# A change to a kernel

A Trainium2 kernel in Tile. Each change is traced through the code before it is run; then its result is given, and at the end why.

## The inputs

The reference program's inputs, by name, type and shape:

~~~text
x: float32 [16, 1024, 256]
adj: int32 [1024, 1024]
L0_gnn_mlp1_w: float32 [256, 512]
L0_gnn_mlp1_b: float32 [512]
L0_gnn_mlp2_w: float32 [512, 256]
L0_gnn_mlp2_b: float32 [256]
L0_gnn_W_fc: float32 [512, 512]
L0_gnn_a_fc: float32 [1024, 1]
L0_gnn_W_hand: float32 [256, 256]
L0_gnn_a_hand: float32 [512, 1]
L1_gnn_W: float32 [256, 256]
L1_gnn_a: float32 [512, 1]
~~~

## The kernel

This version passes the check below. Parts that the changes do not touch are left out, as marked.

~~~python
from contextlib import ExitStack
import concourse.bass as bass
import concourse.tile as tile
from concourse import mybir
from concourse._compat import with_exitstack
from concourse.masks import make_identity
F32 = mybir.dt.float32
BF16 = mybir.dt.bfloat16
I32 = mybir.dt.int32
U8 = mybir.dt.uint8
AF = mybir.ActivationFunctionType
OP = mybir.AluOpType
AX = mybir.AxisListType
PSUM = bass.MemoryType.PSUM
P = 128
HALF = 512
BIG = 1.0e30
EPS = 1e-5
SLOPE_A = 0.2
SLOPE_B = 0.01
from functools import partial
# ... lines 22 to 25 left out
def fast_path(ctx: ExitStack, tc: tile.TileContext, alarm, x, adj, w1, b1, w2, b2, w_fc, a_fc,
              w_hand, a_hand, w_l1, a_l1, out):
    nc = tc.nc
    NB, N, F = x.shape
    H = w1.shape[1]
    NT = N // P
    FC = F // P
    HC = H // P
    NH = N // HALF
    TH = HALF // P
    R = H + 2
    K = H + 1
    const = ctx.enter_context(tc.tile_pool(name="const", bufs=1))
    big = ctx.enter_context(tc.tile_pool(name="big", bufs=1))
    work = ctx.enter_context(tc.tile_pool(name="work", bufs=2))
    small = ctx.enter_context(tc.tile_pool(name="small", bufs=3))
    psum = ctx.enter_context(tc.tile_pool(name="psum", bufs=1, space=PSUM))
    dram = ctx.enter_context(tc.tile_pool(name="dram", bufs=1, space=bass.MemoryType.DRAM))
    def mm_psum(name):
        return psum.tile([P, HALF], F32, tag="mm", name=name, bufs=4)
    def tr_psum(name):
        return psum.tile([P, HALF], F32, tag="tr", name=name, bufs=2)
    def bc_psum(name):
        return psum.tile([P, NH * HALF], F32, tag="bc", name=name, bufs=1)
    def load_x(b, name):
        xt = big.tile([P, NT, F], F32, tag="x", name=f"{name}_{b}", bufs=3)
        nc.sync.dma_start(xt, x[b].rearrange("(t p) f -> p t f", p=P))
        return xt
    x_first = load_x(0, "xn")
    ident = const.tile([P, P], F32, name="ident")
    make_identity(nc, ident)
    ident16 = const.tile([P, P], BF16, name="ident16")
    nc.vector.tensor_copy(ident16, ident)
# ... lines 59 to 64 left out
    nc.gpsimd.affine_select(out=upto, in_=upto, pattern=[[1, P]], compare_op=OP.is_ge, fill=0.0,
                            base=0, channel_multiplier=-1)
    after = const.tile([P, P], F32, name="after")
    nc.vector.tensor_scalar(after, upto, -1.0, 1.0, op0=OP.mult, op1=OP.add)
    w1_sb = const.tile([P, FC, H], F32, name="w1_sb")
    nc.sync.dma_start(w1_sb, w1.rearrange("(c p) h -> p c h", p=P))
    b1_sb = const.tile([P, HC], F32, name="b1_sb")
    nc.sync.dma_start(b1_sb, b1.rearrange("(c p) -> p c", p=P))
    b2_sb = const.tile([P, FC], F32, name="b2_sb")
# ... lines 74 to 76 left out
    def attention_weight(src, vec, kc, fo, parts, name):
        per = fo // parts
        extra = 2 // parts
        lo = 0 if parts == 2 else extra
        t = const.tile([P, kc, parts, per + extra], F32, name=name)
        for g in range(parts):
            nc.sync.dma_start(
                t[:, :, g, lo:lo + per],
# ... lines 85 to 87 left out
        for s in range(2):
            col = t[:, :, s, per] if parts == 2 else t[:, :, 0, s]
            for c in range(kc):
                acc = small.tile([P, 2], F32, tag="wacc", name="wacc")
                for g in range(parts):
                    junk = work.tile([P, HALF], F32, tag="e1", name="wjunk")
                    nc.vector.scalar_tensor_tensor(
                        junk[:, :per], t[:, c, g, lo:lo + per], 1.0,
                        a_bc[:, s, g * per:(g + 1) * per], op0=OP.mult, op1=OP.mult,
# ... lines 97 to 102 left out
    wfc_sb = attention_weight(w_fc, a_fc, HC, H, 2, "wfc_sb")
    w2_sb = const.tile([P, HC, F], F32, name="w2_sb")
    nc.sync.dma_start(w2_sb, w2.rearrange("(c p) o -> p c o", p=P))
    wh_sb = attention_weight(w_hand, a_hand, FC, F, 1, "wh_sb")
    wl_sb = attention_weight(w_l1, a_l1, FC, F, 1, "wl_sb")
    ones = const.tile([P, 1], F32, name="ones")
    nc.vector.memset(ones, 1.0)
    b2_less = const.tile([P, FC], F32, name="b2_less")
    for c in range(FC):
        ps = tr_psum(f"b2_ps_{c}")
        for kc in range(HC):
            nc.tensor.matmul(ps[:, 0:1], lhsT=w2_sb[:, kc, c * P:(c + 1) * P], rhs=ones,
                             start=(kc == 0), stop=(kc == HC - 1))
# ... lines 116 to 119 left out
    zero = work.tile([1, K], F32, tag="carry", name="zero", bufs=2)
# ... lines 121 to 128 left out
    def build_masks(t):
        a_t = work.tile([P, N], I32, tag="rows", name=f"adj_{t}")
        nc.sync.dma_start(a_t, adj[t * P:(t + 1) * P, :])
        valid = work.tile([P, N], BF16, tag="e1", name=f"valid_{t}")
# ... lines 133 to 136 left out
        nc.vector.tensor_scalar(low[:, 1:2], low[:, 1:2], 0.5, None, op0=OP.subtract)
# ... lines 138 to 142 left out
        pt = psum.tile([P, NT, P], BF16, tag="tr", name=f"mask_ps_{t}", bufs=2)
        for j in range(NT):
            nc.tensor.transpose(pt[:, j, :], valid[:, j * P:(j + 1) * P], ident16)
        nc.scalar.copy(edge[:, :, t * P:(t + 1) * P], pt)
    table = []
    scatter_steps = []
    PAIR = 2 * P
    NQ = N // PAIR
    ATT = 8
    def at(lo, hi, steps):
        for i, step in enumerate(steps):
            table.append((lo + (hi - lo) * i / len(steps), len(table), step))
    def wait_for(later, earlier, reason):
        tc.add_manual_dep(later.ins, earlier.ins.name,
                          mybir.DependencyInfo(mybir.DependencyClass.Sync,
                                               mybir.DependencyReason.DATA), reason=reason)
    def cols(t2d, first=0, n=None):
        n = t2d.shape[1] if n is None else n
        return [t2d[:, first + u:first + u + 1] for u in range(n)]
    def row_broadcast(dst, col):
        for u in range(len(col)):
            nc.tensor.transpose(dst[:, u * P:(u + 1) * P], col[u].to_broadcast([P, P]), ident)
    class Norm:
# ... lines 166 to 171 stand in the diff
                                     name=f"mv{self.name}")
                self.rstd = small.tile([P, NT], F32, tag="rstd", name=f"rstd{self.name}")
            st = small.tile([P, nc.vector.BN_STATS_DIM], F32, tag="stats", name="stats")
            nc.vector.bn_stats(st, self.get_x()[:, t, :])
            nc.vector.bn_aggr(self.mv[:, t, :], st)
        def root(self, h):
# ... lines 178 to 203 stand in the diff
        return range(h * TH, (h + 1) * TH)
    class Masked:
        def __init__(self, get_hT, w_sb, slope, b, which):
            self.get_hT, self.w_sb, self.slope, self.name = get_hT, w_sb, slope, f"{which}_{b}"
            self.hm = None
            self.att = {}
            self.out = {}
        def project(self, t):
            if self.hm is None:
                self.hm = big.tile([P, NT, 2 + F + 1], F32, tag="hm", name=f"hm{self.name}",
                                   bufs=2)
                nc.gpsimd.memset(self.hm[:, :, 2 + F:], 1.0)
            ps = mm_psum(f"p{self.name}_{t}")
            hT = self.get_hT()
            for c in range(FC):
                nc.tensor.matmul(ps[:, :2 + F], lhsT=hT[:, c, t * P:(t + 1) * P],
                                 rhs=self.w_sb[:, c, 0, :], start=(c == 0), stop=(c == FC - 1))
            nc.scalar.copy(self.hm[:, t, :2 + F], ps[:, :2 + F])
        def extremes(self):
            f2 = self.hm[:, :, 1]
            self.ext = small.tile([P, 2], F32, tag="ext", name=f"ext{self.name}")
            nc.vector.tensor_reduce(self.ext[:, 0:1], f2, AX.X, OP.max)
            nc.vector.tensor_reduce(self.ext[:, 1:2], f2, AX.X, OP.min)
        def vectors(self):
# ... lines 228 to 236 left out
            nc.vector.tensor_scalar(top[:, 2:3], top[:, 0:1], slope - 1.0, None, op0=OP.mult)
            nc.vector.tensor_scalar(top[:, 3:4], top[:, 0:1], -slope, None, op0=OP.mult)
            nc.vector.scalar_tensor_tensor(trouble[:, 1:2], top[:, 0:1], top[:, 1:2],
                                           trouble[:, 1:2], op0=OP.subtract, op1=OP.max)
            self.qwd = qwd = small.tile([P, 3, NT], F32, tag="qwd", name=f"qwd{self.name}")
            nc.scalar.activation(qwd[:, 0, :], g, AF.Exp, scale=slope - 1.0)
            nc.scalar.activation(qwd[:, 1, :], f2, AF.Exp, bias=top[:, 2:3], scale=1.0 - slope)
            nc.scalar.activation(qwd[:, 2, :], f2, AF.Exp, bias=top[:, 3:4], scale=slope)
            nc.vector.tensor_scalar_max(qwd[:, 1, :], qwd[:, 1, :], W_MIN)
            nc.vector.tensor_scalar_max(qwd[:, 2, :], qwd[:, 2, :], D_MIN)
        def row(self):
            rows_ps = bc_psum(f"rowsps{self.name}")
            row_broadcast(rows_ps, cols(self.qwd[:, 0, :]))
            self.rows = work.tile([P, N], F32, tag="rows", name=f"rows{self.name}")
            nc.scalar.copy(self.rows, rows_ps)
        def scale(self, j):
            nc.scalar.activation(self.hm[:, j, 2:], self.hm[:, j, 2:], AF.Copy,
                                 scale=self.qwd[:, 2, j:j + 1])
        def weight(self, q, j):
            a_t = big.tile([P, PAIR], F32, tag="att", name=f"att{self.name}_{q}_{j}", bufs=ATT)
            nc.vector.scalar_tensor_tensor(a_t, self.rows[:, q * PAIR:(q + 1) * PAIR],
                                           self.qwd[:, 1, j:j + 1],
                                           edge[:, j, q * PAIR:(q + 1) * PAIR], op0=OP.max,
                                           op1=OP.mult)
            self.att[q, j] = a_t
        def product(self, q, j):
            for t in (2 * q, 2 * q + 1):
                if j == 0:
                    self.out[t] = mm_psum(f"o{self.name}_{t}")
                nc.tensor.matmul(self.out[t][:, :F + 1],
                                 lhsT=self.att[q, j][:, (t % 2) * P:(t % 2 + 1) * P],
                                 rhs=self.hm[:, j, 2:], start=(j == 0), stop=(j == NT - 1))
    class Gnn0(Masked):
        def finish(self, t, o_nat):
            ps, name = self.out[t], f"{self.name}_{t}"
            rec = small.tile([P, 1], F32, tag="rec1", name=f"rec{name}")
            nc.vector.reciprocal(rec, ps[:, F:F + 1])
            e = self.e = work.tile([P, F], F32, tag="e2", name=f"e{name}")
            nc.vector.tensor_scalar(e, ps[:, :F], rec, 0.0, op0=OP.mult, op1=OP.min)
            pos = work.tile([P, F], F32, tag="e1", name=f"pos{name}")
            nc.scalar.activation(pos, ps[:, :F], AF.Relu, scale=rec)
            nc.scalar.activation(e, e, AF.Exp)
            nc.scalar.activation(e, e, AF.Exp, bias=neg1)
            nc.gpsimd.tensor_add(pos, pos, o_nat[:, t, :])
            nc.gpsimd.tensor_add(e, e, pos)
            self.out[t] = e
        def update(self, t, xt):
# ... lines 284 to 296 stand in the diff
    class Dense:
        def __init__(self, b):
            self.b = b
            self.resT = self.h_nat = self.oT = self.o_nat = None
            self.hps = {}
            self.writers, self.readers = [], []
            self.parts = {}
            self.got = {}
        def mlp1(self, h, c, hT):
            if self.resT is None:
                self.resT = big.tile([P, HC, N], F32, tag="resT", name=f"resT_{self.b}", bufs=2)
            ps = mm_psum(f"m1_{self.b}_{h}_{c}")
            for kc in range(FC):
                nc.tensor.matmul(ps, lhsT=w1_sb[:, kc, c * P:(c + 1) * P],
                                 rhs=hT[:, kc, h * HALF:(h + 1) * HALF],
                                 start=(kc == 0), stop=(kc == FC - 1))
            nc.scalar.activation(self.resT[:, c, h * HALF:(h + 1) * HALF], ps, AF.Relu,
                                 bias=b1_sb[:, c:c + 1])
        def project(self, t, g):
            if self.h_nat is None:
                self.h_nat = big.tile([P, NT, 2, F + 1], F32, tag="seq", name=f"hnat_{self.b}",
                                      bufs=2)
                self.fs = small.tile([P, 2, NT], F32, tag="fs", name=f"fs_{self.b}")
            ps = mm_psum(f"h_{self.b}_{t}_{g}")
            for kc in range(HC):
                nc.tensor.matmul(ps[:, :F + 1], lhsT=self.resT[:, kc, t * P:(t + 1) * P],
                                 rhs=wfc_sb[:, kc, g, :], start=(kc == 0), stop=(kc == HC - 1))
# ... lines 324 to 327 left out
        def row(self):
# ... lines 329 to 334 left out
            self.r2 = work.tile([P, N], F32, tag="rows", name=f"r2_{b}")
# ... lines 336 to 340 left out
            nc.vector.tensor_scalar(self.top[:, 1:2], self.top[:, 0:1], -1.0, None, op0=OP.mult)
            nc.vector.tensor_scalar(self.top[:, 2:3], self.top[:, 0:1], -SLOPE_A, None,
                                    op0=OP.mult)
            self.ranks = small.tile([P, 3, NT], F32, tag="rank", name=f"rank_{b}")
            nc.gpsimd.memset(self.ranks[:, 0, :], 0.0)
            self.place = small.tile([P, NT], I32, tag="place", name=f"place_{b}")
        def rank(self, t):
            r2, rank = self.r2, self.ranks
            s = self.fs[:, 1, t:t + 1]
            junk = work.tile([P, N], U8, tag="junk", name=f"junk_{self.b}_{t}", bufs=1)
            if t:
                nc.vector.tensor_scalar(junk[:, :t * P], r2[:, :t * P], s, None, op0=OP.is_le,
                                        op1=OP.add, accum_out=rank[:, 0, t:t + 1])
            nc.vector.tensor_scalar(junk[:, t * P:], r2[:, t * P:], s, None, op0=OP.is_lt,
                                    op1=OP.add, accum_out=rank[:, 1, t:t + 1])
            nc.vector.scalar_tensor_tensor(junk[:, t * P:(t + 1) * P], r2[:, t * P:(t + 1) * P], s,
                                           after, op0=OP.is_equal, op1=OP.mult,
                                           accum_out=rank[:, 2, t:t + 1])
            nc.vector.scalar_tensor_tensor(self.place[:, t:t + 1], rank[:, 0, t:t + 1],
                                           rank[:, 1, t:t + 1], rank[:, 2, t:t + 1], op0=OP.add,
                                           op1=OP.add)
        def scatter(self, t):
# ... lines 363 to 366 left out
            if self.b >= 2:
                for reader in dense[self.b - 2].readers:
                    wait_for(made, reader, "the buffer is read")
            for other in self.writers:
                tc.declare_no_dep(made.ins, other.ins, query=mybir.DependencyQuery.ANY_SYNC,
                                  reason="distinct rows")
            self.writers.append(made)
        def query(self):
# ... lines 375 to 377 left out
            nc.scalar.activation(self.q, self.q, AF.Exp, scale=SLOPE_A - 1.0)
            self.signs = small.tile([P, NT], F32, tag="signs", name=f"signs_{self.b}")
        def sign(self, t):
            junk = work.tile([P, N], mybir.dt.int8, tag="junk2", name=f"junk2_{self.b}_{t}",
# ... lines 382 to 384 left out
        def count(self):
            self.k = k = small.tile([P, 2, NT], I32, tag="k", name=f"k_{self.b}")
            nc.vector.tensor_scalar(k[:, 0, :], self.signs, -0.5, N / 2, op0=OP.mult, op1=OP.add)
            nc.vector.tensor_scalar(k[:, 1, :], k[:, 0, :], 3, None, op0=OP.arith_shift_right)
        def read_sorted(self):
            self.xs = big.tile([P, NT, R], F32, tag="seq", name=f"xs_{self.b}", bufs=2)
            rows = sorted_d[self.b % 2].rearrange("(p r) f -> p r f", p=P)
            for h in range(2):
                reader = nc.sync.dma_start(self.xs[:, half(h)], rows[:, half(h)])
# ... lines 394 to 396 left out
        def sums_begin(self):
# ... lines 398 to 400 left out
            self.all_t = work.tile([P, K], F32, tag="part", name=f"all_{b}")
            nc.gpsimd.memset(self.tt[:, 0, :], 0.0)
        def sums_weights(self, h):
            f2 = self.xs[:, half(h), K]
            nc.scalar.activation(self.bd[:, 1, half(h)], f2, AF.Exp, bias=self.top[:, 2:3],
                                 scale=SLOPE_A)
            nc.scalar.activation(self.bd[:, 0, half(h)], f2, AF.Exp, bias=self.top[:, 1:2],
                                 scale=1.0)
        def sum_before(self, r):
            xs, bd, tt = self.xs, self.bd, self.tt
            if r == 0:
                nc.vector.tensor_scalar(tt[:, 1, :], xs[:, 0, :K], bd[:, 1, 0:1], None, op0=OP.mult)
            else:
                nc.vector.scalar_tensor_tensor(tt[:, r + 1, :] if r + 1 < NT else self.all_t,
                                               xs[:, r, :K], bd[:, 1, r:r + 1], tt[:, r, :],
                                               op0=OP.mult, op1=OP.add)
        def write_before(self):
            nc.sync.dma_start(fine_d[self.b % 2][:N, :K].rearrange("(p r) f -> p r f", p=P),
                              self.tt)
        def sum_behind(self, r):
            xs, bd = self.xs, self.bd
            if r == NT - 1:
                nc.vector.tensor_scalar(xs[:, r, :K], xs[:, r, :K], bd[:, 0, r:r + 1], None,
                                        op0=OP.mult)
            else:
                nc.vector.scalar_tensor_tensor(xs[:, r, :K], xs[:, r, :K], bd[:, 0, r:r + 1],
                                               xs[:, r + 1, :K], op0=OP.mult, op1=OP.add)
        def write_behind(self):
            nc.sync.dma_start(fine_d[self.b % 2][:N, K:].rearrange("(p r) f -> p r f", p=P),
                              self.xs[:, :, :K])
        def carry(self, s):
            lhsT, total = ((upto, self.all_t), (after, self.xs[:, 0, :]))[s]
            carry = work.tile([P, K], F32, tag="carry", name=f"carry_{self.b}_{s}", bufs=2)
            for lo, n in ((0, F + 1), (F + 1, F)):
                ps = mm_psum(f"carry_{self.b}_{s}_{lo}")
                nc.tensor.matmul(ps[:, :n], lhsT=lhsT, rhs=total[:, lo:lo + n], start=True,
                                 stop=True)
                nc.scalar.copy(carry[:, lo:lo + n], ps[:, :n])
            coarse = coarse_d[self.b % 2]
            nc.sync.dma_start(coarse[:P, K:] if s else coarse[1:P + 1, :K], carry)
        def gather(self, h, coarse, u):
            if h not in self.got:
                self.got[h] = big.tile([P, TH, 2 * K], F32, tag="seq", name=f"got_{self.b}_{h}",
                                       bufs=2)
            t = h * TH + u
# ... lines 446 to 450 left out
        def share(self, h):
            got = self.got[h]
            qh = self.q[:, h * TH:(h + 1) * TH]
            self.den = den = small.tile([P, 2, TH], F32, tag="den", name=f"den_{self.b}_{h}")
# ... lines 455 to 458 left out
        def mean(self, h, u):
            got, den, name = self.got[h], self.den, f"{self.b}_{h}_{u}"
            part = work.tile([P, K], F32, tag="part", name=f"part_{name}")
            nc.scalar.activation(part, got[:, u, :K], AF.Copy, scale=den[:, 1, u:u + 1])
            hp = self.hps[h, u] = work.tile([P, K], F32, tag="hp", name=f"hp_{name}", bufs=TH)
            nc.vector.scalar_tensor_tensor(hp, got[:, u, K:], den[:, 0, u:u + 1], part,
                                           op0=OP.mult, op1=OP.add)
        def merge(self, h, c):
            ps = tr_psum(f"hpT_{self.b}_{h}_{c}")
            lo = c * P + (c >= HC // 2)
            for u in range(TH):
                nc.tensor.transpose(ps[:, u * P:(u + 1) * P], self.hps[h, u][:, lo:lo + P], ident)
            e = work.tile([P, HALF], F32, tag="e2", name=f"e_{self.b}_{h}_{c}")
# ... lines 472 to 475 left out
        def merge_end(self, h, c):
            ps, e = self.parts.pop((h, c))
            dst = self.resT[:, c, h * HALF:(h + 1) * HALF]
            nc.vector.scalar_tensor_tensor(e, ps, 0.0, e, op0=OP.max, op1=OP.add)
            nc.gpsimd.tensor_add(dst, dst, e)
        def mlp2(self, h, c):
            if self.oT is None:
                self.oT = big.tile([P, FC, N], F32, tag="hT", name=f"oT_{self.b}", bufs=2)
            ps = mm_psum(f"m2_{self.b}_{h}_{c}")
            for kc in range(HC):
                nc.tensor.matmul(ps, lhsT=w2_sb[:, kc, c * P:(c + 1) * P],
                                 rhs=self.resT[:, kc, h * HALF:(h + 1) * HALF],
                                 start=(kc == 0), stop=(kc == HC - 1))
            nc.scalar.activation(self.oT[:, c, h * HALF:(h + 1) * HALF], ps, AF.Relu,
                                 bias=b2_less[:, c:c + 1])
        def natural(self, q):
            if self.o_nat is None:
                self.o_nat = big.tile([P, NT, F], F32, tag="onat", name=f"onat_{self.b}", bufs=1)
            ps = tr_psum(f"on_{self.b}_{q}")
            for u in range(2):
                for c in range(FC):
                    t = 2 * q + u
                    nc.tensor.transpose(ps[:, u * F + c * P:u * F + (c + 1) * P],
# ... lines 499 to 505 stand in the diff
    def load_first(b):
        xn[b] = load_x(b, "xn")
    def load_again(b):
        xs[b] = load_x(b, "x")
    for b in range(NB):
        dense[b] = Dense(b)
        norm1[b] = Norm(lambda b=b: xn[b], b, 0)
        norm2[b] = Norm(lambda b=b: xs[b], b, 1)
        gnn0[b] = Gnn0(lambda b=b: dense[b].oT, wh_sb, SLOPE_A, b, "a")
        gnn1[b] = Gnn1(lambda b=b: norm2[b].hT, wl_sb, SLOPE_B, b, "b")
    def each(f, *ranges):
        out = [()]
        for r in ranges:
            out = [o + (i,) for o in out for i in r]
# ... lines 520 to 574 stand in the diff
        m, n = gnn0[b], norm2[b]
        at(t0 + 1.9, t0 + 1.9, [m.vectors])
        at(t0 + 6, t0 + 6, [m.row])
        at(t0 + 6.5, t0 + 12, each(m.scale, range(NT)))
        weights(m, 0, t0 + 8, t0 + 13)
        at(t0 + 3, t0 + 3, [partial(load_again, b)])
        at(t0 + 4, t0 + 15, each(dense[b].natural, range(NT // 2)))
        at(t0 + 17, t0 + 45, each(m.product, range(NQ), range(NT)))
        for q in range(1, NQ):
            weights(m, q, t0 + 11.5 + 7 * q, t0 + 18 + 7 * q)
        for t in range(NT):
            lo = t0 + 24.2 + 7 * (t // 2) + 0.6 * (t % 2)
            at(lo, lo, [lambda t=t: m.finish(t, dense[b].o_nat)])
            at(lo + 3.6, lo + 3.6, [lambda t=t: m.update(t, xs[b])])
            at(lo + 7, lo + 7, [partial(n.stats, t)])
        for h in range(NH):
# ... lines 591 to 629 stand in the diff
        masked_first(base, b)
        second_norm(base, b)
        masked_second(base + PERIOD, b)
        if b + 1 < NB:
            dense_begin(base, b + 1)
# ... lines 635 to 645 stand in the diff
    with tc.manual_schedule(engines={engine.PE, engine.DVE, engine.Activation, engine.SP}):
        for _, _, step in sorted(table, key=lambda entry: entry[:2]):
            traced = nc.cur_bb.bb.instructions
            n = len(traced)
            step()
            is_scatter = getattr(step, "func", None) in scatter_steps
            for ins in traced[n:]:
                if ins.engine != engine.Pool:
                    continue
                before = [] if last is None else [last]
                if is_scatter:
                    scatters.append(ins)
                else:
                    before, scatters, last = before + scatters, [], ins
                for other in before:
                    tc.add_manual_dep(ins, other.name,
                                      mybir.DependencyInfo(mybir.DependencyClass.NoSync,
                                                           mybir.DependencyReason.DATA),
                                      reason="order of GpSimd")
    nc.vector.tensor_scalar(trouble[:, 1:2], trouble[:, 1:2], SPREAD, None, op0=OP.is_gt)
    nc.vector.tensor_max(trouble[:, 0:1], trouble[:, 0:1], trouble[:, 1:2])
    all_ps = tr_psum("all_ps")
    row_broadcast(all_ps[:, :P], [trouble[:, 0:1]])
# ... lines 669 to 671 left out
def general_path(ctx: ExitStack, tc: tile.TileContext, x, adj, w1, b1, w2, b2, w_fc, a_fc,
                  w_hand, a_hand, w_l1, a_l1, out):
    nc = tc.nc
    NB, N, F = x.shape
    H = w1.shape[1]
    NT = N // P
    FC = F // P
    HC = H // P
    NH = N // HALF
    TH = HALF // P
    const = ctx.enter_context(tc.tile_pool(name="const", bufs=1))
    big = ctx.enter_context(tc.tile_pool(name="big", bufs=1))
    work = ctx.enter_context(tc.tile_pool(name="work", bufs=2))
    small = ctx.enter_context(tc.tile_pool(name="small", bufs=3))
    psum = ctx.enter_context(tc.tile_pool(name="psum", bufs=1, space=PSUM))
    def mm_psum(name):
        return psum.tile([P, HALF], F32, tag="mm", name=name, bufs=4)
    def tr_psum(name):
        return psum.tile([P, HALF], F32, tag="tr", name=name, bufs=2)
    def bc_psum(name):
        return psum.tile([P, NH, HALF], F32, tag="bc", name=name, bufs=1)
    def load_x(b):
        xt = big.tile([P, NT, F], F32, tag="x", name=f"x_{b}", bufs=2)
        nc.sync.dma_start(xt, x[b].rearrange("(t p) f -> p t f", p=P))
        return xt
    x_next = load_x(0)
    ident = const.tile([P, P], F32, name="ident")
    make_identity(nc, ident)
    ident16 = const.tile([P, P], BF16, name="ident16")
    nc.vector.tensor_copy(ident16, ident)
# ... lines 702 to 707 left out
    w1_sb = const.tile([P, FC, H], F32, name="w1_sb")
    nc.sync.dma_start(w1_sb, w1.rearrange("(c p) h -> p c h", p=P))
    b1_sb = const.tile([P, HC], F32, name="b1_sb")
    nc.sync.dma_start(b1_sb, b1.rearrange("(c p) -> p c", p=P))
    b2_sb = const.tile([P, FC], F32, name="b2_sb")
# ... lines 713 to 715 left out
    def attention_weight(src, vec, kc, fo, parts, first, name):
# ... lines 717 to 724 left out
        for s in range(2):
            col = t[:, :, s, 0] if parts == 2 else t[:, :, 0, s]
            for c in range(kc):
                acc = small.tile([P, 2], F32, tag="wacc", name="wacc")
                for g in range(parts):
                    junk = work.tile([P, HALF], F32, tag="w", name="wjunk")
                    nc.vector.scalar_tensor_tensor(
                        junk[:, :per], t[:, c, g, first:], 1.0,
                        a_bc[:, s, g * per:(g + 1) * per], op0=OP.mult, op1=OP.mult,
# ... lines 734 to 739 left out
    wfc_sb = attention_weight(w_fc, a_fc, HC, H, 2, 1, "wfc_sb")
    w2_sb = const.tile([P, HC, F], F32, name="w2_sb")
    nc.sync.dma_start(w2_sb, w2.rearrange("(c p) o -> p c o", p=P))
    wh_sb = attention_weight(w_hand, a_hand, FC, F, 1, 2, "wh_sb")
    wl_sb = attention_weight(w_l1, a_l1, FC, F, 1, 2, "wl_sb")
# ... lines 745 to 747 left out
    def build_masks(t):
        for h in range(NH):
            a_t = work.tile([P, HALF], I32, tag="w", name="adj_t")
            nc.sync.dma_start(a_t, adj[t * P:(t + 1) * P, h * HALF:(h + 1) * HALF])
            for k, cmp in enumerate((OP.is_gt, OP.not_equal)):
                nc.vector.tensor_scalar(valid[k][:, t, h * HALF:(h + 1) * HALF], a_t, 0.0, None,
                                        op0=cmp)
        for k in range(2):
            some = small.tile([P, 1], F32, tag="some", name="some")
            nc.vector.tensor_reduce(some, valid[k][:, t, :], AX.X, OP.max)
            nc.vector.tensor_scalar(empty[k][:, t:t + 1], some, 1.0, BIG, op0=OP.subtract,
                                    op1=OP.mult)
            miss = work.tile([P, N], BF16, tag="e1", name="miss")
            nc.vector.tensor_scalar(miss, valid[k][:, t, :], 0.0, some, op0=OP.is_equal,
                                    op1=OP.mult)
            pt = psum.tile([P, NT, P], BF16, tag="tr", name="mask_ps", bufs=2)
# ... lines 764 to 766 left out
    def norm_transpose(xt, b, which):
        stats = small.tile([P, NT, nc.vector.BN_STATS_DIM], F32, tag="stats", name="stats")
        mv = small.tile([P, NT, nc.vector.BN_AGGR_DIM], F32, tag="mv", name="mv")
        for t in range(NT):
            nc.vector.bn_stats(stats[:, t, :], xt[:, t, :])
            nc.vector.bn_aggr(mv[:, t, :], stats[:, t, :])
        rstd = small.tile([P, NT], F32, tag="rstd", name="rstd")
        nc.gpsimd.tensor_scalar_add(rstd, mv[:, :, 1], EPS)
        nc.gpsimd.tensor_tensor(rstd, rstd, power, OP.pow)
        hT = big.tile([P, FC, N], F32, tag="hT", name=f"hT{which}_{b}", bufs=2)
        for h in range(NH):
            ps = [tr_psum(f"nt{which}_{b}_{h}_{c}") for c in range(FC)]
            for u in range(TH):
                t = h * TH + u
                hn = work.tile([P, F], F32, tag="hn", name=f"hn{which}_{b}_{t}")
                nc.vector.tensor_scalar(hn, xt[:, t, :], mv[:, t, 0:1], rstd[:, t:t + 1],
                                        op0=OP.subtract, op1=OP.mult)
                for c in range(FC):
                    nc.tensor.transpose(ps[c][:, u * P:(u + 1) * P], hn[:, c * P:(c + 1) * P], ident)
            for c in range(FC):
                nc.scalar.activation(hT[:, c, h * HALF:(h + 1) * HALF], ps[c], AF.Relu)
        return hT
    def row_broadcast(dst, col):
        for u in range(len(col)):
            nc.tensor.transpose(dst[:, u * P:(u + 1) * P], col[u].to_broadcast([P, P]), ident)
# ... lines 792 to 794 left out
    def dense_attention(h_nat, b, resT):
# ... lines 796 to 801 left out
        nc.vector.tensor_scalar(top[:, 1:2], top[:, 0:1], -1.0, None, op0=OP.mult)
        nc.vector.tensor_scalar(top[:, 2:3], top[:, 0:1], -SLOPE_A, None, op0=OP.mult)
        bd = small.tile([P, 2, NT], F32, tag="bd", name=f"bd_{b}")
        nc.scalar.activation(bd[:, 0, :], f2, AF.Exp, bias=top[:, 1:2], scale=1.0)
        nc.scalar.activation(bd[:, 1, :], f2, AF.Exp, bias=top[:, 2:3], scale=SLOPE_A)
# ... lines 807 to 809 left out
        nc.vector.scalar_tensor_tensor(m, s, SLOPE_A, s, op0=OP.mult, op1=OP.max)
        ac = small.tile([P, 2, NT], F32, tag="ac", name=f"ac_{b}")
        nc.vector.tensor_sub(ac[:, 0, :], s, m)
        nc.vector.scalar_tensor_tensor(ac[:, 1, :], s, SLOPE_A, m, op0=OP.mult, op1=OP.subtract)
        nc.scalar.activation(ac, ac, AF.Exp)
        for h in range(NH):
            rows_ps = bc_psum(f"rows_{b}_{h}")
            row_broadcast(rows_ps[:, 0, :], cols(ac[:, 0, :], h * TH, TH))
            row_broadcast(rows_ps[:, 1, :], cols(ac[:, 1, :], h * TH, TH))
            rows = work.tile([P, 2, HALF], F32, tag="rows", name=f"rowsd_{b}_{h}")
            nc.scalar.copy(rows, rows_ps)
            att = []
            part = work.tile([P, HALF], F32, tag="part", name=f"part_{b}_{h}", bufs=1)
            for j in range(NT):
                w = work.tile([P, HALF], F32, tag="w", name=f"wd_{b}_{h}_{j}")
                nc.scalar.activation(w, rows[:, 1, :], AF.Copy, scale=bd[:, 1, j:j + 1])
                a_t = big.tile([P, HALF], F32, tag="att", name=f"attd_{b}_{h}_{j}", bufs=16)
                nc.vector.scalar_tensor_tensor(a_t, rows[:, 0, :], bd[:, 0, j:j + 1], w,
                                               op0=OP.mult, op1=OP.max)
# ... lines 829 to 834 left out
            def products(c):
                accs[c] = mm_psum(f"acc_{b}_{h}_{c}")
                lo = 1 + (c % 2) * P
                for j in range(NT):
                    nc.tensor.matmul(accs[c], lhsT=h_nat[:, j, c // 2, lo:lo + P], rhs=att[j],
# ... lines 840 to 842 left out
            for u in range(TH):
                nc.tensor.matmul(sums[:, u:u + 1], lhsT=part[:, u * P:(u + 1) * P], rhs=ones,
                                 start=True, stop=True)
            rec = small.tile([P, TH], F32, tag="rec", name=f"rec_{b}_{h}")
            nc.vector.reciprocal(rec, sums[:, :TH])
            inv_ps = tr_psum(f"invps_{b}_{h}")
            row_broadcast(inv_ps, cols(rec))
            inv = work.tile([P, HALF], F32, tag="inv", name=f"inv_{b}_{h}", bufs=1)
            nc.scalar.copy(inv, inv_ps)
            for c in range(HC):
# ... lines 853 to 855 left out
                hp = work.tile([P, HALF], F32, tag="e1", name=f"hp_{b}_{h}_{c}")
                nc.vector.tensor_mul(hp, accs[c], inv)
                e = work.tile([P, HALF], F32, tag="e2", name=f"e_{b}_{h}_{c}")
# ... lines 859 to 863 left out
    def project(hT, w_sb, kc, name):
# ... lines 865 to 873 left out
    def masked_attention(hm, k, slope, name, finish):
# ... lines 875 to 880 left out
        nc.vector.tensor_scalar(lift[:, 1:2], lift[:, 0:1], -1.0, 1.0, op0=OP.mult, op1=OP.add)
        g = work.tile([P, N], F32, tag="g", name=f"g_{name}", bufs=1)
        nc.scalar.activation(g, r2f, AF.Identity, bias=lift[:, 1:2])
        mx = small.tile([P, NT], F32, tag="mx", name=f"mx_{name}")
        for t in range(NT):
            junk = work.tile([P, N], BF16, tag="junk", name=f"junk_{name}_{t}", bufs=1)
            nc.vector.tensor_tensor_reduce(junk, valid[k][:, t, :], g, 1.0, 0.0, OP.mult, OP.max,
                                           accum_out=mx[:, t:t + 1])
        s = small.tile([P, NT], F32, tag="s", name=f"sm_{name}")
        nc.vector.scalar_tensor_tensor(s, mx, lift[:, 1:2], empty[k], op0=OP.subtract, op1=OP.add)
        nc.vector.tensor_add(s, s, f1)
        m = small.tile([P, NT], F32, tag="m", name=f"mm_{name}")
        nc.vector.scalar_tensor_tensor(m, s, slope, s, op0=OP.mult, op1=OP.max)
        uv = small.tile([P, 2, NT], F32, tag="ac", name=f"uv_{name}")
        nc.vector.tensor_sub(uv[:, 0, :], f1, m)
        nc.vector.scalar_tensor_tensor(uv[:, 1, :], f1, slope, m, op0=OP.mult, op1=OP.subtract)
        sf2 = small.tile([P, NT], F32, tag="sf2", name=f"sf2_{name}")
        nc.vector.tensor_scalar_mul(sf2, f2, slope)
        for h in range(NH):
            rows_ps = bc_psum(f"rowsps_{name}_{h}")
            row_broadcast(rows_ps[:, 0, :], cols(uv[:, 0, :], h * TH, TH))
            row_broadcast(rows_ps[:, 1, :], cols(uv[:, 1, :], h * TH, TH))
            rows = work.tile([P, 2, HALF], F32, tag="rows", name=f"rows_{name}_{h}")
            nc.scalar.copy(rows, rows_ps)
            att = []
            for j in range(NT):
                w = work.tile([P, HALF], F32, tag="w", name=f"w_{name}_{h}_{j}")
# ... lines 908 to 911 left out
                nc.vector.scalar_tensor_tensor(a_t, masked[k][:, j, h * HALF:(h + 1) * HALF], -BIG,
                                               a_t, op0=OP.mult, op1=OP.min)
                nc.scalar.activation(a_t, a_t, AF.Exp)
                att.append(a_t)
            for u in range(TH):
# ... lines 917 to 920 left out
                finish(h * TH + u, ps)
    def mlp1(hT, b):
        resT = big.tile([P, HC, N], F32, tag="resT", name=f"resT_{b}", bufs=1)
        for h in range(NH):
            for c in range(HC):
                ps = mm_psum(f"m1_{b}_{h}_{c}")
                for kc in range(FC):
                    nc.tensor.matmul(ps, lhsT=w1_sb[:, kc, c * P:(c + 1) * P],
                                     rhs=hT[:, kc, h * HALF:(h + 1) * HALF],
                                     start=(kc == 0), stop=(kc == FC - 1))
# ... lines 931 to 935 left out
    def project_fc(resT, h_nat, b, tiles):
        for t in tiles:
            for g in range(2):
                ps = mm_psum(f"h_{b}_{t}_{g}")
                for kc in range(HC):
                    nc.tensor.matmul(ps[:, :F + 1], lhsT=resT[:, kc, t * P:(t + 1) * P],
                                     rhs=wfc_sb[:, kc, g, :], start=(kc == 0), stop=(kc == HC - 1))
                nc.scalar.copy(h_nat[:, t, g, :], ps[:, :F + 1])
    def mlp2(resT, b):
        oT = big.tile([P, FC, N], F32, tag="hT", name=f"oT_{b}", bufs=2)
        for h in range(NH):
            for c in range(FC):
                ps = mm_psum(f"m2_{b}_{h}_{c}")
                for kc in range(HC):
                    nc.tensor.matmul(ps, lhsT=w2_sb[:, kc, c * P:(c + 1) * P],
                                     rhs=resT[:, kc, h * HALF:(h + 1) * HALF],
                                     start=(kc == 0), stop=(kc == HC - 1))
                nc.scalar.activation(oT[:, c, h * HALF:(h + 1) * HALF], ps, AF.Relu,
                                     bias=b2_sb[:, c:c + 1])
        hm = project(oT, wh_sb, FC, f"hm0_{b}")
        o_nat = big.tile([P, NT, F], F32, tag="onat", name=f"onat_{b}", bufs=1)
        for q in range(NT // 2):
            ps = tr_psum(f"on_{b}_{q}")
            for u in range(2):
                for c in range(FC):
                    t = 2 * q + u
                    nc.tensor.transpose(ps[:, u * F + c * P:u * F + (c + 1) * P],
                                        oT[:, c, t * P:(t + 1) * P], ident)
# ... lines 964 to 966 left out
    def finish_gnn0(xt, o_nat, b):
        def finish(t, ps):
            rec = small.tile([P, 1], F32, tag="rec1", name=f"rec0_{b}_{t}")
            nc.vector.reciprocal(rec, ps[:, F:F + 1])
            e = work.tile([P, F], F32, tag="e2", name=f"e0_{b}_{t}")
            nc.vector.tensor_scalar(e, ps[:, :F], rec, 0.0, op0=OP.mult, op1=OP.min)
            pos = work.tile([P, F], F32, tag="e1", name=f"pos_{b}_{t}")
            nc.scalar.activation(pos, ps[:, :F], AF.Relu, scale=rec)
            nc.scalar.activation(e, e, AF.Exp)
            nc.scalar.activation(e, e, AF.Exp, bias=neg1)
            nc.gpsimd.tensor_add(pos, pos, o_nat[:, t, :])
            nc.gpsimd.tensor_add(e, e, pos)
            nc.vector.scalar_tensor_tensor(xt[:, t, :], e, 0.0, xt[:, t, :], op0=OP.max, op1=OP.add)
        return finish
    def finish_gnn1(xt, b):
        def finish(t, ps):
            rec = small.tile([P, 1], F32, tag="rec1", name=f"rec1_{b}_{t}")
            nc.vector.reciprocal(rec, ps[:, F:F + 1])
            r = work.tile([P, F], F32, tag="e1", name=f"r_{b}_{t}")
            nc.scalar.activation(r, ps[:, :F], AF.Relu, scale=rec)
            nc.gpsimd.tensor_add(xt[:, t, :], xt[:, t, :], r)
            if t % TH == TH - 1:
                t0 = t - TH + 1
                nc.sync.dma_start(out[b, t0 * P:(t + 1) * P, :].rearrange("(t p) f -> p t f", p=P),
                                  xt[:, t0:t + 1, :])
        return finish
# ... lines 993 to 995 left out
    for b in range(NB):
        xt, more = x_next, b + 1 < NB
# ... lines 998 to 1000 left out
        if b == 0:
            for t in range(NT):
                build_masks(t)
        hm, o_nat = mlp2(resT, b)
        if more:
            resT = mlp1(norm_transpose(x_next, b + 1, 0), b + 1)
        masked_attention(hm, 0, SLOPE_A, f"a_{b}", finish_gnn0(xt, o_nat, b))
# ... lines 1008 to 1010 left out
        hm = project(norm_transpose(xt, b, 1), wl_sb, FC, f"hm1_{b}")
        if more:
            project_fc(resT, h_nat, b + 1, range(NT // 2, NT))
        masked_attention(hm, 1, SLOPE_B, f"b_{b}", finish_gnn1(xt, b))
def two_layer_gat(tc, *args):
    nc = tc.nc
    with tc.tile_pool(name="alarm", bufs=1) as pool:
# ... lines 1018 to 1040 left out
~~~

## The check

Each version is built for the chip and then run in the instruction-level simulator with its race detector on. The run must end, and the outputs must be finite and agree with the reference within bounds. A version can fail by a data race, a semaphore race, a deadlock, NaN or inf, wrong values, a read of memory that it has not written, or a refusal by the build. The simulator fills memory that was never written with NaN and refuses most reads of bytes that still belong to an earlier tile. Tile gives a tile its slot at its first write; tiles of one tag take their slots in the order in which the code first writes them, while other ready work may be reordered; a deadlock over slots is found when the kernel is built.

## Change 1, to the kernel above

~~~diff
--- before.py
+++ after.py
@@ -166,6 +166,7 @@
         def __init__(self, get_x, b, which):
             self.get_x, self.name = get_x, f"{which}_{b}"
             self.mv = self.hT = None
+            self.hn = {}
         def stats(self, t):
             if self.mv is None:
                 self.mv = small.tile([P, NT, nc.vector.BN_AGGR_DIM], F32, tag="mv",
@@ -178,26 +179,28 @@
             r = self.rstd[:, h * TH:(h + 1) * TH]
             nc.gpsimd.tensor_scalar_add(r, self.mv[:, h * TH:(h + 1) * TH, 1], EPS)
             nc.gpsimd.tensor_tensor(r, r, power[:, :TH], OP.pow)
+        def center(self, t):
+            hn = self.hn[t] = work.tile([P, F], F32, tag="hn", name=f"hn{self.name}_{t}", bufs=TH)
+            nc.vector.tensor_scalar(hn, self.get_x()[:, t, :], self.mv[:, t, 0:1],
+                                    self.rstd[:, t:t + 1], op0=OP.subtract, op1=OP.mult)
         def turn(self, t):
             h, u = divmod(t, TH)
             if self.hT is None:
                 self.hT = big.tile([P, FC, N], F32, tag="hT", name=f"hT{self.name}", bufs=2)
             if u == 0:
                 self.ps = [tr_psum(f"nt{self.name}_{h}_{c}") for c in range(FC)]
-            hn = work.tile([P, F], F32, tag="hn", name=f"hn{self.name}_{t}")
-            nc.vector.tensor_scalar(hn, self.get_x()[:, t, :], self.mv[:, t, 0:1],
-                                    self.rstd[:, t:t + 1], op0=OP.subtract, op1=OP.mult)
             for c in range(FC):
-                nc.tensor.transpose(self.ps[c][:, u * P:(u + 1) * P], hn[:, c * P:(c + 1) * P],
-                                    ident)
+                nc.tensor.transpose(self.ps[c][:, u * P:(u + 1) * P],
+                                    self.hn[t][:, c * P:(c + 1) * P], ident)
             if u == TH - 1:
                 for c in range(FC):
                     nc.scalar.activation(self.hT[:, c, h * HALF:(h + 1) * HALF], self.ps[c],
                                          AF.Relu)
         def stats_steps(self, h):
             return [partial(self.stats, t) for t in tiles(h)] + [partial(self.root, h)]
-        def turn_steps(self, h):
-            return [partial(self.turn, t) for t in tiles(h)]
+        def turn_at(self, t0, h, ahead=2.5):
+            at(t0 - ahead, t0 - ahead + 1.6, [partial(self.center, t) for t in tiles(h)])
+            at(t0, t0 + 0.1, [partial(self.turn, t) for t in tiles(h)])
     def half(h):
         return slice(h * TH, (h + 1) * TH)
     def tiles(h):
@@ -284,13 +287,15 @@
             nc.vector.scalar_tensor_tensor(xt[:, t, :], self.out[t], 0.0, xt[:, t, :], op0=OP.max,
                                            op1=OP.add)
     class Gnn1(Masked):
-        def finish(self, t, xt, b):
+        def finish(self, t):
             ps = self.out[t]
             rec = small.tile([P, 1], F32, tag="rec1", name=f"rec{self.name}_{t}")
             nc.vector.reciprocal(rec, ps[:, F:F + 1])
             r = work.tile([P, F], F32, tag="e1", name=f"r{self.name}_{t}")
             nc.scalar.activation(r, ps[:, :F], AF.Relu, scale=rec)
-            nc.vector.tensor_add(xt[:, t, :], xt[:, t, :], r)
+            self.out[t] = r
+        def update(self, t, xt):
+            nc.vector.tensor_add(xt[:, t, :], xt[:, t, :], self.out[t])
         def store(self, h, xt, b):
             nc.sync.dma_start(out[b, h * HALF:(h + 1) * HALF, :].rearrange("(t p) f -> p t f", p=P),
                               xt[:, h * TH:(h + 1) * TH, :])
@@ -499,7 +504,8 @@
                                         self.oT[:, c, t * P:(t + 1) * P], ident)
             nc.scalar.activation(self.o_nat[:, 2 * q:2 * q + 2, :],
                                  ps.rearrange("p (u f) -> p u f", u=2), AF.Identity, bias=neg1)
-    PERIOD = 136.0
+    PERIOD = 142.0
+    BETWEEN = (99.0, 101.3, 103.6, 105.9, 107.7, 109.4, 110.8, 113.1)
     xn = {0: x_first}
     xs = {}
     norm1, norm2, dense, gnn0, gnn1 = {}, {}, {}, {}, {}
@@ -520,55 +526,54 @@
         return [partial(f, *o) for o in out]
     def first_norm(t0, b):
         n = norm1[b]
-        at(t0 - 30, t0 - 26, n.stats_steps(0))
-        at(t0 - 26, t0 - 22, n.stats_steps(1))
-        at(t0 - 6.5, t0 - 6.2, n.turn_steps(0))
-        at(t0 - 2.5, t0 - 2.2, n.turn_steps(1))
+        at(t0 - 38, t0 - 34, n.stats_steps(0))
+        at(t0 - 30, t0 - 26, n.stats_steps(1))
+        n.turn_at(t0 - 5, 0)
+        n.turn_at(t0 - 0.6, 1)
     def first_mlp(lo, hi, b):
         d = dense[b]
         at(lo, hi, [lambda h=h, c=c: d.mlp1(h, c, norm1[b].hT)
                     for h in range(NH) for c in range(HC)])
-    def dense_rows(spans, b):
-        steps = [partial(dense[b].project, t, 1) for t in range(NT)]
-        for lo, hi, n in spans:
-            at(lo, hi, steps[:n])
-            steps = steps[n:]
+    def dense_rows(times, b):
+        for t in range(NT):
+            at(times[t], times[t], [partial(dense[b].project, t, 1)])
     def dense_begin(t0, b):
         d = dense[b]
-        at(t0 - 2, t0 - 2, [d.row])
-        at(t0 + 0, t0 + 15, [partial(d.project, t, 0) for t in range(NT)])
-        at(t0 + 0.5, t0 + 17, each(d.rank, range(NT)))
+        at(t0 - 24, t0 - 24, [d.row])
+        at(t0 - 22, t0 - 6, each(d.rank, range(NT)))
+        at(t0 + 0, t0 + 16, [partial(d.project, t, 0) for t in range(NT)])
         scatter_steps.append(d.scatter)
         at(t0 + 2.1, t0 + 18.1, each(scatter_steps[-1], range(NT)))
-        at(t0 + 18, t0 + 18, [d.query])
+        at(t0 + 16.5, t0 + 16.5, [d.query])
         at(t0 + 19, t0 + 19, [d.read_sorted])
     def dense_sums(t0, b):
         d = dense[b]
-        at(t0 + 20, t0 + 34, each(d.sign, range(NT)))
+        at(t0 + 18, t0 + 32, each(d.sign, range(NT)))
         at(t0 + 19, t0 + 19, [d.sums_begin])
         for h in range(2):
-            at(t0 + 25 + 4 * h, t0 + 25 + 4 * h, [partial(d.sums_weights, h)])
-            at(t0 + 26 + 4 * h, t0 + 30 + 4 * h, each(d.sum_before, tiles(h)))
-        at(t0 + 34, t0 + 34, [d.write_before])
-        at(t0 + 34, t0 + 44, each(d.sum_behind, range(NT - 1, -1, -1)))
-        at(t0 + 44, t0 + 44, [d.write_behind])
+            at(t0 + 27 + 4 * h, t0 + 27 + 4 * h, [partial(d.sums_weights, h)])
+            at(t0 + 28 + 4 * h, t0 + 32 + 4 * h, each(d.sum_before, tiles(h)))
+        at(t0 + 36, t0 + 36, [d.write_before])
+        at(t0 + 36, t0 + 46, each(d.sum_behind, range(NT - 1, -1, -1)))
+        at(t0 + 46, t0 + 46, [d.write_behind])
         at(t0 + 47, t0 + 47, [d.count])
-        at(t0 + 55, t0 + 55, each(d.carry, range(2)))
+        at(t0 + 57, t0 + 57, each(d.carry, range(2)))
     def dense_end(t0, b):
         d, m = dense[b], gnn0[b]
         for h in range(NH):
-            at(t0 + 58 + 4 * h, t0 + 62 + 4 * h, each(d.gather, [h], [0], range(TH)))
-            at(t0 + 70 + 7 * h, t0 + 77 + 7 * h, each(d.gather, [h], [1], range(TH)))
-            lo = t0 + 84 + 9.2 * h
+            at(t0 + 60 + 4 * h, t0 + 64 + 4 * h, each(d.gather, [h], [0], range(TH)))
+            at(t0 + 72 + 7 * h, t0 + 79 + 7 * h, each(d.gather, [h], [1], range(TH)))
+            lo = t0 + 94 + 12.2 * h
             at(lo, lo, [partial(d.share, h)])
-            at(lo + 0.1, lo + 3, each(d.mean, [h], range(TH)))
-            at(lo + 3, lo + 11, each(d.merge, [h], range(HC)))
-            at(lo + 5.5, lo + 13.5, each(d.merge_end, [h], range(HC)))
-        at(t0 + 104, t0 + 114.5, each(d.mlp2, range(NH), range(FC))[:3])
-        at(t0 + 118, t0 + 121.5, each(m.project, tiles(0)))
-        at(t0 + 121.5, t0 + 121.5, [partial(d.mlp2, NH - 1, FC - 1)])
-        at(t0 + 130.5, t0 + 134, each(m.project, tiles(1)))
-        at(t0 + 135, t0 + 135, [m.extremes])
+            at(lo + 0.1, lo + 1.5, each(d.mean, [h], range(TH)))
+            lo = t0 + 98 + 12.2 * h
+            at(lo, lo + 9.2, each(d.merge, [h], range(HC)))
+            at(lo + 2.5, lo + 11.7, each(d.merge_end, [h], range(HC)))
+        for i, lo in enumerate((115, 117.2, 126, 129.5)):
+            at(t0 + lo, t0 + lo, [partial(d.mlp2, i // FC, i % FC)])
+        at(t0 + 133, t0 + 136.5, each(m.project, tiles(0)))
+        at(t0 + 137.5, t0 + 141, each(m.project, tiles(1)))
+        at(t0 + 141.5, t0 + 141.5, [m.extremes])
     def weights(m, q, lo, hi):
         at(lo, hi, each(m.weight, [q], range(NT)))
     def masked_first(t0, b):
@@ -591,39 +596,39 @@
             at(t0 + 40 + 15 * h, t0 + 40 + 15 * h, [partial(n.root, h)])
     def second_norm(t0, b):
         n, m = norm2[b], gnn1[b]
-        at(t0 + 61.2, t0 + 61.3, n.turn_steps(0))
-        at(t0 + 73.2, t0 + 73.3, n.turn_steps(1))
-        at(t0 + 73.5, t0 + 80.5, each(m.project, range(NT)))
-        at(t0 + 81.5, t0 + 81.5, [m.extremes])
-        at(t0 + 83, t0 + 83, [m.vectors])
-        at(t0 + 108, t0 + 130, each(m.scale, range(NT)))
+        n.turn_at(t0 + 59.3, 0)
+        n.turn_at(t0 + 73.3, 1)
+        at(t0 + 77, t0 + 84, each(m.project, range(NT)))
+        at(t0 + 84.5, t0 + 84.5, [m.extremes])
+        at(t0 + 86, t0 + 86, [m.vectors])
+        at(t0 + 120, t0 + 130, each(m.scale, range(NT)))
     def masked_second(t0, b):
         m = gnn1[b]
-        at(t0 + 38.5, t0 + 38.5, [m.row])
+        at(t0 + 37.5, t0 + 37.5, [m.row])
         at(t0 + 45, t0 + 73, each(m.product, range(NQ), range(NT)))
         for q in range(NQ):
             weights(m, q, t0 + 39.5 + 7 * q, t0 + 44.9 + 7 * q)
         for t in range(NT):
             lo = t0 + 52.2 + 7 * (t // 2) + 0.6 * (t % 2)
-            at(lo, lo, [lambda t=t: m.finish(t, xs[b], b)])
+            at(lo, lo, [partial(m.finish, t)])
+            at(lo + 1.5, lo + 1.5, [lambda t=t: m.update(t, xs[b])])
         for h in range(NH):
-            at(t0 + 61 + 14 * h, t0 + 61 + 14 * h, [lambda h=h: m.store(h, xs[b], b)])
+            at(t0 + 62 + 14 * h, t0 + 62 + 14 * h, [lambda h=h: m.store(h, xs[b], b)])
     base = -1 * PERIOD
-    first_norm(base - 18, 0)
-    first_mlp(base - 20, base - 20, 0)
-    dense_rows([(base - 19, base - 5, NT)], 0)
+    first_norm(base - 42, 0)
+    first_mlp(base - 41, base - 41, 0)
+    dense_rows([base - 40 + 1.7 * t for t in range(NT)], 0)
     dense_begin(base, 0)
-    at(base - 15, base - 15, [partial(load_first, 1)])
-    first_norm(base + 48, 1)
-    first_mlp(base + 48, base + 62, 1)
-    at(base - 14.8, base - 0.5, each(build_masks, range(TH)))
+    at(base - 39, base - 39, [partial(load_first, 1)])
+    first_norm(base + 55, 1)
+    first_mlp(base + 56, base + 70, 1)
+    at(base - 38, base - 25, each(build_masks, range(TH)))
     at(base + 19.5, base + 25, each(build_masks, range(TH, TH + 2)))
     at(base + 48.2, base + 52, each(build_masks, range(TH + 2, NT)))
     dense_sums(base, 0)
     dense_end(base, 0)
-    at(base + 50, base + 50, [partial(load_first, 2)])
-    dense_rows([(base + 96, base + 104, 4), (base + 114.6, base + 118, 2),
-                (base + 125, base + 128, 2)], 1)
+    at(base + 58, base + 58, [partial(load_first, 2)])
+    dense_rows([base + t for t in BETWEEN], 1)
     first_norm(base + PERIOD, 2)
     for b in range(NB):
         base = b * PERIOD
@@ -635,11 +640,10 @@
             dense_sums(base, b + 1)
             dense_end(base, b + 1)
         if b + 2 < NB:
-            first_mlp(base + 81.6, base + 96, b + 2)
-            dense_rows([(base + 96.1, base + 103.5, 4), (base + 114.6, base + 118, 2),
-                        (base + 125, base + 128, 2)], b + 2)
+            first_mlp(base + 84.1, base + 98, b + 2)
+            dense_rows([base + t for t in BETWEEN], b + 2)
         if b + 3 < NB:
-            at(base + 75.5, base + 75.5, [partial(load_first, b + 3)])
+            at(base + 80, base + 80, [partial(load_first, b + 3)])
             first_norm(base + PERIOD, b + 3)
     scatters, last = [], None
     engine = mybir.EngineType
~~~

### Trace

1. Hunks in order.
- Norm gains `self.hn = {}`.
- `center` is split out of `turn`; tag "hn" goes from 2 buffers to TH.
- `turn_at` replaces `turn_steps`.
- Gnn1.finish keeps `r` (tag "e1") until a new `update`.
- PERIOD 136 becomes 142, and BETWEEN is new.
- Times move for the norms, rows, ranks, sums, merges, mlp2 and projections. These touch tags "seq", "rows", "hT", "resT", "x", "hm", "hp", "e2", "mv", "qwd" and PSUM tags mm (4), tr (2), bc (1).
- Gnn1 `row`, `finish`, `update` and `store` move, as do the prologue calls and `load_first`.

2. Shapes. K = H + 1 is split into F + 1 and F in `carry`, so H = 2F. `edge` and the old `[:3]` over NH*FC = 4 fit N = 1024, F = 256, H = 512. Hence NT = 8, TH = 4, FC = 2, HC = 4. PE, DVE, Activation and SP follow the sorted table, so it is enough that every slot is released earlier in the table than its next owner's first write.

3. Does "hn" with 4 buffers suffice? For norm1 with t0 = 142, half 0 centers at 134.5, 134.9, 135.3, 135.7 and turns at 137 to 137.075. Half 1 centers at 138.9 to 140.1 and turns at 141.4. Norm2 centers at 56.8 to 58.0, turns at 59.3, then centers at 70.8 to 72.0 and turns at 73.3. No fifth hn is written before the four are transposed. `self.hn[t]` is stored by `center` under the key that `turn` reads.

4. Are mv and rstd ready for `center`? Norm1 stats run at t0-38 and t0-30, each ending in `root`. Norm2 stats are at lo+7: t = 3 gives 38.8 before root at 40, and t = 7 gives 52.8 before root at 55. Both roots precede 56.8. `center` for norm2[b] reads xs[b] after the Gnn0 updates (last at 49.4); Gnn1 updates come a period later.

5. PSUM tr, two slots. `turn` takes both at u = 0. Merges start at 98, 100.3, 102.6, 104.9, and merge_end comes at 100.5, 102.8, 105.1, 107.4. The third merge (102.6) finds the first released at 100.5. Half 1 runs 110.2 to 119.6. The turns at 137 and 141.4 and the naturals from 146 are clear. The prologue is tighter: norm1[1] has t0 = -87, so its turns are at -92, -91.975, -91.95, -91.925. Masks run at -93.8 and -91.9. A mask between two turns would ask for a third tr slot and stick; -91.9 falls just after -91.925, so the slots are free by then.

6. PSUM mm, four slots. Products of Gnn0 start pairs at 17, 24, 31, 38, with finishes at 24.2, 24.8 and so on; Gnn1 pairs start at 45, 52, 59, 66. More than two are held only for about 0.8 after each boundary. Carry at 57 falls in 52.8 to 59, with two free. Last `project(t, 0)` is at 14, Gnn1 `project` starts at 77 after finish at 73.8, mlp1 starts at 84.1, rows run 99 to 113.1 and mlp2 is at 115, 117.2, 126, 129.5. None falls in a full window.

7. Gnn1 split. Finishes at 52.2 and 52.8 leave two "e1" tiles until 53.7 and 54.3; the next finish is at 59.2. Gnn0's `pos` ends by 45.8, and the last masks lie in the prologue before any Gnn1 finish. Store 0 at 62 follows update 3 at 61.3; store 1 at 76 follows update 7 at 75.3. The update is a DVE add of two SBUF tiles that both start at partition 0, so no differing quadrants arise.

8. Tag "x", three buffers. x[b] lives from 3 to 218, xn[b+3] from 80 to 140.1, x[b+1] from 145. At 80, x[b-1] has been stored at 76. Prologue: xn0, xn1 (-181), xn2 (-84), x0 (3). xn1's last center is before -88, xn3 comes at 80. Three are never exceeded.

9. Tag "seq", two buffers. h_nat is first written at 99 of the preceding period and read until scatter at 16.1. xs loads at 19 and is used until carry at 57. got 0 comes at 60 and got 1 at 64. The means end at 95.2 and 107.4. The next h_nat at 99 takes got 0's slot. The lines that give tt its tag are left out. Tag "hp": half 0 is merged by 104.9, before the means at 106.3.

10. Tag "rows", two buffers, with `Dense.row` now at t0-24. If the unseen `sign` lines read r2, it lives until 30.25. Gnn0 rows live 6 to 38.2, Gnn1 rows start at 37.5. Only r2 and Gnn0 rows overlap until 30.25, so one slot is free at 37.5. Prologue masks at -122.5 and -119.75 each use and free the other slot in turn.

11. Does the earlier rank read anything unwritten? fs[:, 1] comes from `project(t, 1)`, last at 113.1 = t0-28.9, before row at t0-24. For batch 0 the last is -170.1 against row at -166. Scatter t at 2.1+2t follows project t at 2t and every rank. Query at 16.5 follows the last project at 14.

12. Tags hT and resT. Norm1 hT lives from about -5 to 96.3, norm2 hT from 59.4 to 83.1, oT from 115 to 155. At most two live. resT[b+2] starts at 84.1, while resT[b] went with its last mlp2 in the period before. mlp2 half 0 at 115 follows merge_end 107.4; half 1 at 126 follows 119.6.

13. Tags hm and att. Gnn1[b] hm ends at 214.1, the next Gnn1 hm begins at 219, and Gnn0[b+1] holds the other from 133 to 187. Gnn1 weight(0, 7) at 44.225 follows Gnn0 product(3, 7) at 44.125, so the att slot is released first.

14. Sums: sum_before ends at 35, write_before is at 36, and sum_behind starts at 36 but is added after it. sum_behind writes only `:K`, sparing the column that `sums_weights` reads. GpSimd order: the memset in `row` at 118 sits behind merge_end adds at 117.3, whose DVE part is earlier, so no cycle forms.

15. Space: "hn" grows by 2 x 1024 B = 2 KiB per partition. Several tiles (edge, tt, bd, a_bc) are in left-out lines, so no total can be formed. The visible pools are large, so a refusal remains possible.

16. Weighing: no fault is found. The riskiest new placement is norm1[1]'s turn beside the mask at -91.9, closed by `at(t0, t0 + 0.1, ...)` ending at -91.925. The residual risks are SBUF space and the unseen lines. The forecast is a pass.

Verdict before the run: it passes the check (chance of passing: 82 in 100).

### Result

The version passed the check.

## Why change 1 passed

A near version deadlocked:

~~~text
DeadlockException: Deadlock detected!
Tile hpT_0_0_3_1036 (needed by I-1037, InstMatmult from kernel.py::475) is waiting for a slot of tag 'tr' of pool 'psum' (bufs=2); all of that tag's slots are held by hpT_0_0_1_973, hpT_0_0_2_995.
Tile hp_0_1_0_1006 (needed by I-1007, InstTensorScalarPtr from kernel.py::469) is waiting for a slot of tag 'hp' of pool 'work' (bufs=4); all of that tag's slots are held by hp_0_0_0_942, hp_0_0_1_946, hp_0_0_2_950, hp_0_0_3_954.
Tile part_0_1_2_1025 (needed by I-1026, InstActivation from kernel.py::467) is waiting for a slot of tag 'part' of pool 'work' (bufs=2); all of that tag's slots are held by part_0_1_0_1004, part_0_1_1_1010.
[cut]
~~~

From that version to this one (the hunks that bear on the fault; 5 others are left out):

~~~diff
--- before.py
+++ after.py
@@ -562,11 +564,12 @@
             at(t0 + 60 + 4 * h, t0 + 64 + 4 * h, each(d.gather, [h], [0], range(TH)))
             at(t0 + 72 + 7 * h, t0 + 79 + 7 * h, each(d.gather, [h], [1], range(TH)))
-            lo = t0 + 93 + 9.5 * h
+            lo = t0 + 94 + 12.2 * h
             at(lo, lo, [partial(d.share, h)])
-            at(lo + 0.1, lo + 3, each(d.mean, [h], range(TH)))
-            lo = t0 + 98 + 9.2 * h
+            at(lo + 0.1, lo + 1.5, each(d.mean, [h], range(TH)))
+            lo = t0 + 98 + 12.2 * h
             at(lo, lo + 9.2, each(d.merge, [h], range(HC)))
             at(lo + 2.5, lo + 11.7, each(d.merge_end, [h], range(HC)))
-        at(t0 + 119, t0 + 133, each(d.mlp2, range(NH), range(FC)))
+        for i, lo in enumerate((115, 117.2, 126, 129.5)):
+            at(t0 + lo, t0 + lo, [partial(d.mlp2, i // FC, i % FC)])
         at(t0 + 133, t0 + 136.5, each(m.project, tiles(0)))
         at(t0 + 137.5, t0 + 141, each(m.project, tiles(1)))
~~~

The place that separates the two versions is the handover from half 0 to half 1 in `dense_end`. Tag `hp` has `bufs=TH`, four slots, and all four half-0 tiles are read by every `merge(0, c)`, the last at 104.9. Here the half-1 means start at 106.3, because `lo = t0 + 94 + 12.2 * h`, so the slots are free. Merges at 102.6 and 104.9 find `tr` slots released by `merge_end` at 100.5 and 102.8.

In the near version `lo = t0 + 93 + 9.5 * h` put `mean(1, 0)` at 102.6. The message shows `hp_0_1_0` waiting while `hp_0_0_0` to `hp_0_0_3` hold the tag. DVE keeps table order under `manual_schedule`, so `merge_end(0, 1)` at 102.8 stood behind that mean and could not release `hpT_0_0_1`. `hpT_0_0_3` then found both `tr` slots held, and its transposes are the last readers of the half-0 `hp` tiles: a cycle. `part_0_1_2` waiting behind `part_0_1_0` and `part_0_1_1` is a consequence.

The deciding rule, a slot frees only after its last reader while each scheduled engine keeps table order, comes from the code and the message. The build stopped, so no program reached a chip.

The trace in hindsight. The forecast was right. Step 9 decided it: "half 0 is merged by 104.9, before the means at 106.3"; step 5 recounted the `tr` half. Step 16 still named the mask at -91.9 as the riskiest placement and never joined the two tags on DVE.

Step 1 counts Gnn1 `finish` among the steps that move: its time `lo` is unchanged, and only its body is split. Step 12, "oT from 115 to 155": the last `natural` is at 154.25. Step 13, "from 133 to 187": the last Gnn0 product is at 186.125. None of these changes a verdict.

Steps 9, 10 and 15 rested partly on left-out lines (the tag of `tt`, the reads in `sign`, the space total). The pass settles that the space suffices and that those slots fit in the build.

To carry over. When steps of a hand-ordered table are moved, check that, where all slots of a reused tag are held, the first write of its next tile comes after the last reader of the tile whose slot it takes, and that no release this reader depends on sits behind that write on the same in-order engine.
